# A change to a kernel

A Trainium2 kernel in raw Bass. Each change is traced through the code before it is run; then its result is given, and at the end why.

## The inputs

From the reference program:

~~~python
kernel_name = 'mk_vit_tower_d1_tok_img768_r4_5d4c5c'
~~~

The reference program's inputs, by name, type and shape:

~~~text
x: float32 [16, 3, 112, 112]
L0_tok_conv1_w: float32 [64, 3, 3, 3]
L0_tok_conv1_b: float32 [64]
L0_tok_gn1_g: float32 [64]
L0_tok_gn1_b: float32 [64]
L0_tok_rconv1_w: float32 [64, 64, 3, 3]
L0_tok_rconv1_b: float32 [64]
L0_tok_gn2_g: float32 [64]
L0_tok_gn2_b: float32 [64]
L0_tok_rconv2_w: float32 [64, 64, 3, 3]
L0_tok_rconv2_b: float32 [64]
L0_tok_proj_w: float32 [192, 64, 16, 16]
L0_tok_proj_b: float32 [192]
L0_tok_row_emb: float32 [256, 192]
L0_tok_col_emb: float32 [256, 192]
L0_attn_Wqkv: float32 [192, 576]
L0_attn_bqkv: float32 [576]
L0_attn_Wproj: float32 [192, 192]
L0_attn_bproj: float32 [192]
L0_ffn_gumbel_weights: float32 [3]
L0_ffn_n1l_g: float32 [192]
L0_ffn_n1l_b: float32 [192]
L0_ffn_n1s_g: float32 [192]
L0_ffn_n1s_b: float32 [192]
L0_ffn_w_qkv: float32 [192, 576]
L0_ffn_w_proj: float32 [192, 192]
L0_ffn_b_proj: float32 [192]
L0_ffn_n2l_g: float32 [192]
L0_ffn_n2l_b: float32 [192]
L0_ffn_n2s_g: float32 [192]
L0_ffn_n2s_b: float32 [192]
L0_ffn_w_fc1: float32 [192, 768]
L0_ffn_b_fc1: float32 [768]
L0_ffn_w_fc2: float32 [768, 192]
L0_ffn_b_fc2: float32 [192]
~~~

## The kernel

This version passes the check below. Parts that the changes do not touch are left out, as marked.

~~~python
import concourse.bass as bass
from concourse import mybir
from contextlib import ExitStack
import numpy as np
F32, F16 = mybir.dt.float32, mybir.dt.float16
ALU, ACT = mybir.AluOpType, mybir.ActivationFunctionType
B, C, P, CH, E = 16, 3, 16, 64, 192
HP = 7
ROWS = B * HP
NPAT = ROWS * HP
SL, WD = 9, 18
PAD = SL * WD
HALF = 8 * P
U = 8
Q = 4
UNITS = NPAT // U
GU = 14
GROUPS = UNITS // GU
# ... lines 19 to 23 left out
WS = 64.0
EPS = 1e-5
TR = 55
DENSE = SL * P
NCH = 6
# ... lines 29 to 32 left out
class Chain:
    def __init__(self, eng, sem, base):
        self.eng, self.sem, self.at = eng, sem, base
    def did(self, ins):
        ins.then_inc(self.sem, 1)
        self.at = self.at + 1
    def wait(self):
        self.eng.wait_ge(self.sem, self.at)
def build_front(nc, a, emb, xs, ts, wrd):
    scr = nc.dram_tensor("x_planes", (12, PLANE), F16)
    wlod = nc.dram_tensor("w_lo", (128, HALF * E), F16)
    with ExitStack() as ctx:
        def sb(name, shape, dt=F32):
            return ctx.enter_context(nc.sbuf_tensor("sb_" + name, shape, dt))
        def sem(name):
            return ctx.enter_context(nc.semaphore(name))
# ... lines 49 to 54 left out
        ghl = [sb(f"ghl_{i}", [128, 2, U * PAD], F16) for i in range(2)]
        g2f = sb("g2f", [128, U, HALF])
        im = [sb(f"im_{i}", [KC, U * PAD], F16) for i in range(2)]
        rws = sb("rws", [128, 2, 6, 128], F16)
        w1s = sb("w1s", [KC, 128], F16)
        grp = sb("grp", [128, 128])
        par = sb("par", [128, 7])
        N1, N2 = (0, 1), (2, 3)
# ... lines 63 to 84 stand in the diff
        xhl = b0[0:ROWS, n:n + 12 * 7 * PAD].rearrange("p (q n) -> p q n", q=12)
        n += 12 * 7 * PAD
        fws = b0[:, n:n + 1536].rearrange("p (h t m) -> p h t m", h=2, t=6)
# ... lines 88 to 104 left out
        rc = [[ctx.enter_context(nc.psum_tensor(f"rc{i}{q}", [128, 512], F32)) for q in range(2)] for i in range(2)]
        c1 = [ctx.enter_context(nc.psum_tensor(f"c1_{q}", [128, 512], F32)) for q in range(2)]
        pj = ctx.enter_context(nc.psum_tensor("pj", [128, 512], F32))
        st = ctx.enter_context(nc.psum_tensor("st", [128, 512], F32))
        s_wld, s_xld, s_wprep, s_w1s = sem("weights_loaded"), sem("x_loaded"), sem("weights_prepared"), sem("w1_placed")
        s_cst, s_xvar, s_xstd, s_xz, s_xhl, s_xch = (sem("constants"), sem("x_var"), sem("x_std"), sem("x_zeroed"),
# ... lines 111 to 121 left out
        s_ms, s_st, s_rd = ([sem(f"{n}{s}") for s in (1, 2)] for n in ("moments", "group_means", "means_read"))
        s_dch, s_pch, s_sh = ([sem(f"{n}{s}") for s in (1, 2)] for n in ("dve_chain", "pool_chain", "affine"))
# ... lines 124 to 130 stand in the diff
            group(0, 0, True)
            with eng.Fori(0, (GROUPS - 1) // 2) as i:
# ... lines 133 to 139 left out
        def _(sp):
# ... lines 141 to 145 left out
            sp.dma_start(grp[:, :], a["grp"]).then_inc(s_wld, 16)
            def load_proj(n, p):
                sp.dma_start(stage[p], a["proj"][:, bass.ds(n * (U * DENSE), U * DENSE)]).then_inc(s_pld[p], 16)
# ... lines 149 to 167 left out
            for c in range(C):
                sp.dma_start(xs.rearrange("(r w) (c n) -> r c w n", w=7, c=C)[:, c], xt[:, c]).then_inc(s_scr, 16)
# ... lines 170 to 194 left out
            sp.dma_start(wlod.ap(), b1[:, 0:HALF * E]).then_inc(s_wst, 16)
            sp.sem_inc(s_emb, 16)
            def load_chunk(g, c):
                sp.wait_ge(s_pc, (g - 1) * NCH + c + 1)
                sp.dma_start(wlo[:, c % 2, 0:CHN[c], :].rearrange("p n e -> p (n e)"),
                             wlod.ap()[:, CHS[c] * E:(CHS[c] + CHN[c]) * E]).then_inc(s_wch[c % 2], 16)
            def group(g, b, first):
                if not first:
                    sp.wait_ge(s_wst, 16)
                for j in range(GU // 2):
# ... lines 205 to 208 left out
                    if not first and j < NCH:
                        load_chunk(g, j)
                if not first:
# ... lines 212 to 252 stand in the diff
                w = wide[s]
                ch = Chain(pool, s_pch[stage_], n * 6)
                mean, sq, (t1, t2, t3, t4, t5) = mst[s][:, 0, :], mst[s][:, 1, :], (tmp[s][:, k, :] for k in range(5))
                bias, gam, bet = (wid[:, stage_, k, 0:w] for k in range(3))
                pool.wait_ge(s_rd[stage_], n + 2)
                ch.did(gp.tensor_tensor(t1, mean, mean, ALU.mult))
                ch.did(gp.tensor_tensor(t2, mean, bias, ALU.subtract))
                ch.wait()
                ch.did(gp.tensor_tensor(t3, sq, t1, ALU.subtract))
                ch.wait()
                ch.did(gp.tensor_tensor(t5, t3, half_neg[:, 0:w], ALU.pow))
                ch.wait()
                ch.did(gp.tensor_tensor(gsc[s][:, :], t5, gam, ALU.mult))
                ch.wait()
                ch.did(gp.tensor_tensor(t4, t2, gsc[s][:, :], ALU.mult))
                ch.wait()
                gp.tensor_tensor(gsh[s][:, :], bet, t4, ALU.subtract).then_inc(s_sh[stage_], 1)
# ... lines 270 to 282 left out
        def _(act):
            def fold_step(i, p, first):
                n = 2 * i + p
                for q in range(2):
                    act.wait_ge(s_fold, 2 * n + q + 1)
                    nc.scalar.activation(whi[:, :, bass.ds(n * U + q * Q, Q)].rearrange("p n e -> p e n"),
                                         rc[p][q][:, :].rearrange("p (e n) -> p e n", e=Q),
                                         ACT.Copy, scale=1.0 / WS).then_inc(s_whi, 1)
# ... lines 291 to 293 left out
                for k, bank in enumerate((c1[0], c1[1], pj)):
                    nc.scalar.activation(tev[p][:, :, 3 * P * k:3 * P * (k + 1)],
                                         bank[0:TR, 0:384].rearrange("p (e n) -> p e n", e=U),
                                         ACT.Copy, scale=1.0 / (WS * WS)).then_inc(s_tev, 1)
# ... lines 298 to 303 left out
            def gelu1(k, q, guard=True):
                act.wait_ge(s_sh[0], k + 1)
                if guard:
                    act.wait_ge(s_sp1, k - 1)
                for m in range(Q):
                    ins = nc.scalar.activation(g1f[:, q * Q + m, :], c1[q][:, m * HALF:(m + 1) * HALF], ACT.Gelu,
                                               bias=gsh[q][:, m:m + 1], scale=gsc[q][:, m:m + 1])
                ins.then_inc(s_g1, 1)
# ... lines 312 to 321 left out
            def gelu2_at(u, q, p):
                s = N2[p]
                act.wait_ge(s_sh[1], u + 1)
                act.wait_ge(s_sp2, 2 * u + q + 1)
                for m in range(Q):
                    ins = nc.scalar.activation(g2f[:, q * Q + m, :], rc[p][q][:, m * HALF:(m + 1) * HALF], ACT.Gelu,
                                               bias=gsh[s][:, q * Q + m:q * Q + m + 1],
                                               scale=gsc[s][:, q * Q + m:q * Q + m + 1])
                ins.then_inc(s_g2, 1)
# ... lines 331 to 337 left out
        def _(pe):
# ... lines 339 to 349 left out
            def run(gen, count=None):
                last = None
                for k, last in enumerate(gen):
                    if count is not None and k + 1 == count:
                        break
                return last
            def fold_step(i, p, first):
                n = 2 * i + p
                pe.wait_ge(s_psp, 2 * n + 2)
                for q in range(2):
                    if not first:
                        pe.wait_ge(s_wlo, 2 * (n - 2) + q + 1)
                    run(bands(rc[p][q][:, :], fws, ghl[p], q)).then_inc(s_fold, 1)
# ... lines 363 to 376 left out
            def conv1(q, p):
                v = im[p][:, :].rearrange("p (g r w) -> p g r w", g=U, r=SL)
                nc.tensor.matmul(c1[q][:, :], w1s[:, :], v[:, q * Q:q * Q + Q, 0:8, 0:P], start=True, stop=True)
                nc.tensor.matmul(c1[q][0:CH, :].rearrange("p (g n) -> p g n", g=Q)[:, :, 0:P], w1s[:, 0:CH],
                                 v[:, q * Q:q * Q + Q, 8, 0:P], start=True, stop=True).then_inc(s_c1, 1)
            def means(stage_, s, n, other):
# ... lines 383 to 391 stand in the diff
                    yield nc.tensor.matmul(pj[0:G, 0:E], g2[:, b, 0, :, n], whi[:, n, :], start=(n == 0), stop=False)
                    yield nc.tensor.matmul(pj[0:G, 0:E], g2[:, b, 0, :, n], wlo[:, c % 2, n - CHS[c], :], start=False, stop=False)
                    yield nc.tensor.matmul(pj[0:G, 0:E], g2[:, b, 1, :, n], whi[:, n, :], start=False, stop=(n == HALF - 1))
            def chunk_waits(g, c):
                if c == 0:
                    pe.wait_ge(s_sp2, 2 * GU * g + 2)
                    pe.wait_ge(s_pjr, g)
                pe.wait_ge(s_wch[c % 2], 16 * ((NCH // 2) * (g - 1) + c // 2 + 1))
            def emit(u, q, p, g, b, first, im_count, s_idx=None):
                k2 = not (first and p == 0)
                pe.wait_ge(s_sp1, 2 * u + q + 1)
                pe.wait_ge(s_g2, 2 * u + q + 1)
                conv = bands(rc[p][q][:, :], rws, ghl[p], q)
# ... lines 405 to 412 left out
                means(0, N1[q], 2 * u + q + 2, u - (q == 0) if k2 else 0)
                last = run(proj)
                if last is not None and part == 3:
                    last.then_inc(s_pj if c == NCH - 1 else s_pc, 1)
                    if c == NCH - 1:
                        pe.sem_inc(s_pc, 1)
                run(conv, 4)
                if q == 1:
# ... lines 421 to 426 stand in the diff
            def group0(g, b, first):
                def pair(u0, j, first):
# ... lines 429 to 455 left out
            for c in range(NCH):
                chunk_waits(GROUPS, c)
                last = run(project(0, CHS[c], CHS[c] + CHN[c]))
                last.then_inc(s_pj if c == NCH - 1 else s_pc, 1)
        @block.vector
        def _(dve):
# ... lines 462 to 465 left out
            v.tensor_tensor(tst32[:, TR - 1:TR], par[:, 0:1], par[:, 6:7], ALU.add).then_inc(s_wprep, 1)
            dve.wait_ge(s_wprep, 1)
            n = 1
            for src, dst in ((rst32, rws), (fst32, fws), (tst32, tws), (w1st32, w1hl)):
                hi, lo = (dst[:, k].rearrange("p a b -> p (a b)") if len(dst.shape) == 4 else dst[:, k, :] for k in range(2))
                v.tensor_scalar(hi, src, WS, None, ALU.mult).then_inc(s_wprep, 1)
                dve.wait_ge(s_wprep, n + 1)
                v.scalar_tensor_tensor(lo, src, WS, hi, ALU.mult, ALU.subtract).then_inc(s_wprep, 1)
                n += 2
            assert n == W1_READY == W_READY
            def proj_split(i, p, first):
# ... lines 477 to 482 left out
                v.tensor_scalar(hi, src, WS, None, ALU.mult).then_inc(s_psp, 1)
                dve.wait_ge(s_psp, 2 * n + 1)
                v.scalar_tensor_tensor(lo, src, WS, hi, ALU.mult, ALU.subtract).then_inc(s_psp, 1)
# ... lines 486 to 501 left out
            for k in range(21):
                ins = v.bn_aggr(xmv[:, k, :], x6[:, k, :])
            ins.then_inc(s_xhl, 1)
            dve.wait_ge(s_xhl, 1)
            v.tensor_scalar(xsd[:, 0, :], xmv[:, :, 1], 256.0 / 255.0, None, ALU.mult).then_inc(s_xvar, 1)
# ... lines 507 to 513 left out
            v.tensor_scalar(xsd[:, 2, :], xsd[:, 1, :], 1e-6, float(P) ** 0.5, ALU.add, ALU.mult).then_inc(s_xvar, 1)
# ... lines 515 to 517 left out
            for k in range(21):
                t = xt[:, k // 7, k % 7, :]
                v.tensor_scalar(t, t, xmv[:, k, 0:1], xsd[:, 0, k:k + 1], ALU.subtract, ALU.mult).then_inc(s_xch, 1)
# ... lines 521 to 523 left out
            for q in range(6):
                c, pr = q // 2, q % 2
                src = xt[:, c].rearrange("p w (r k j) -> p w r k j", k=2, j=P)[:, :, :, pr, :]
# ... lines 527 to 529 left out
                dve.wait_ge(s_xhl, 2 * q + 2)
                v.tensor_tensor(dst[1], src, dst[0], ALU.subtract).then_inc(s_xhl, 1)
            with dve.Fori(2, FU // 2 - 1) as i:
# ... lines 533 to 540 stand in the diff
                    v.tensor_scalar(wid[:, s, k, :], one, 0.0, par[:, 3 * s + k:3 * s + k + 1], ALU.mult, ALU.add)
            v.tensor_scalar(par[:, 0:1], par[:, 0:1], WS, None, ALU.mult).then_inc(s_wid, 1)
            v.tensor_scalar(par[:, 3:4], par[:, 3:4], WS, None, ALU.mult).then_inc(s_wid, 1)
            dve.wait_ge(s_wid, 2)
            for s in range(2):
                ins = v.tensor_scalar(wid[:, s, 0, :], one, 0.0, par[:, 3 * s:3 * s + 1], ALU.mult, ALU.add)
            ins.then_inc(s_padz, 1)
# ... lines 548 to 550 left out
            v.sem_inc(s_rd[0], 1)
            v.sem_inc(s_rd[1], 1)
            v.sem_inc(s_pjr, 1)
            v.sem_inc(s_sp2, 2)
            def channel_stats(stage_, s, n0, src, at):
                for m in range(Q):
                    v.bn_stats(bn6[s][:, at + m, :], src[:, m * HALF:(m + 1) * HALF]).then_inc(s_dch[stage_], 1)
            def moments(stage_, s, n0):
                ch = Chain(dve, s_dch[stage_], n0)
# ... lines 560 to 574 stand in the diff
                hi, lo = (ghl[p][:, h, :].rearrange("p (g r w) -> p g r w", g=U, r=SL)[:, q * Q:q * Q + Q, :, 1:17]
                          for h in range(2))
                parts = ((slice(0, 128), slice(1, 8), slice(1, 8)), (slice(0, 64), slice(8, 9), slice(0, 1)),
                         (slice(64, 128), slice(0, 1), slice(0, 1)))
                for half, to, at in parts:
                    ins = v.tensor_copy(hi[half, :, to, :], src[half, :, at, :])
                ins.then_inc(s_sp1h, 1)
                dve.wait_ge(s_sp1h, k + 1)
                for half, to, at in parts:
                    ins = v.tensor_tensor(lo[half, :, to, :], src[half, :, at, :], hi[half, :, to, :], ALU.subtract)
                ins.then_inc(s_sp1, 1)
            def split2(k, q, buf, slot):
                dve.wait_ge(s_g2, k + 5)
                src = g2f[:, q * Q:q * Q + Q, :]
# ... lines 589 to 591 left out
                v.tensor_tensor(lo, src, hi, ALU.subtract).then_inc(s_sp2, 1)
            def group(g, b, first):
                def slot(u, q, p, j, head, first):
                    k = 2 * u + q
# ... lines 596 to 602 stand in the diff
                            channel_stats(1, N2[p], None, rc[p][0], 0)
                        else:
                            channel_stats(1, N2[1 - p], None, rc[1 - p][1], Q)
# ... lines 606 to 612 stand in the diff
                               (2 * GU + 2 * p + q - 3) * Q if old else j * U * 2 + (2 * p + q - 3) * Q)
                    if q == 0 and n2:
                        read_means(1, N2[1 - p], u - 1)
# ... lines 616 to 624 left out
            def tokens(g):
                dve.wait_ge(s_pj, g + 2)
                dve.wait_ge(s_emb, 16 * g + 16)
                v.tensor_scalar(tok[:, :], pj[0:G, 0:E], 1.0 / WS, None, ALU.mult).then_inc(s_pjr, 1)
            dve.wait_ge(s_c1, 2)
            channel_stats(0, 0, None, c1[0], 0)
# ... lines 631 to 637 stand in the diff
            group(0, 0, True)
            dve.wait_ge(s_wst, 16)
            with dve.Fori(0, (GROUPS - 1) // 2) as i:
                group(2 * i + 1, 1, False)
                tokens(2 * i)
                group(2 * i + 2, 0, False)
                tokens(2 * i + 1)
# ... lines 645 to 659 stand in the diff
                            d = py - ky + 1
# ... lines 661 to 676 stand in the diff
NT = 8
TI = HP * HP
NH, HS = 12, 16
HID = 4 * E
HC = E // 2
HT = NH // 2
NTOK = NT * 128
LOWEST = float(np.finfo(np.float32).min)
def build_tail(nc, a, emb, xs, wrd, out):
    with ExitStack() as ctx:
        def sb(name, shape, dt=F32):
            return ctx.enter_context(nc.sbuf_tensor("tl_" + name, shape, dt))
        def sem(name):
            return ctx.enter_context(nc.semaphore("t_" + name))
        ident = sb("ident", [128, 128])
        ones = sb("ones", [1, 128])
# ... lines 693 to 697 left out
        wr = sb("wr", [HC, 2, C * P * P + 1])
        wrT = sb("wrT", [128, 6, E])
        brow = sb("brow", [1, 5, E])
# ... lines 701 to 704 left out
        xst = sb("xst", [128, NT, C * P * P])
# ... lines 706 to 709 left out
        st6 = sb("st6", [128, NT, 6])
        mv = sb("mv", [128, NT, 2])
# ... lines 712 to 717 stand in the diff
        pr = [sb(f"pr{i}", [128, NH, 64]) for i in range(2)]
        mx = [sb(f"mx{i}", [128, NH]) for i in range(2)]
# ... lines 720 to 722 left out
        y = sb("y", [128, E])
        yT = sb("yT", [HC, 2, 128])
# ... lines 725 to 731 stand in the diff
        w2 = sb("w2", [128, 6, E])
        w2v = sb("w2v", [128, 3, 6, E])
        gw = sb("gw", [128, 3])
        hid = [big[:, i * 3072:(i + 1) * 3072].rearrange("p (j n) -> p j n", j=6) for i in range(2)]
        bank = [ctx.enter_context(nc.psum_tensor(f"bank{i}", [128, 512], F32)) for i in range(8)]
# ... lines 737 to 741 left out
        wrt_p, wrt_c = sem("wrT_psum"), sem("wrT_copied")
        AX = mybir.AxisListType
# ... lines 744 to 750 stand in the diff
        y_p, y_c, yt_p, yt_c, o_p, o_c = (sem("y_psum"), sem("y_done"), sem("yT_psum"), sem("yT_copied"),
                                          sem("o_psum"), sem("o_added"))
# ... lines 753 to 755 left out
        def _(sp):
# ... lines 757 to 759 left out
            sp.dma_start(wr[:, :, :], wrd.rearrange("(e p) n -> p e n", e=2)).then_inc(d_tl, 16)
# ... lines 761 to 797 left out
        def _(pool):
            nc.gpsimd.memset(khalf[:, :], -0.5).then_inc(zer, 1)
            nc.gpsimd.memset(ones[:, :], 1.0).then_inc(zer, 1)
# ... lines 801 to 803 left out
            nc.gpsimd.memset(vt[:, :, :, :], 0.0).then_inc(vz, 1)
# ... lines 805 to 807 left out
            def kblocks(at, t):
# ... lines 809 to 812 left out
                for i in range(2):
                    for k in range(2):
                        src = qkT[:, 2 + k, t * 128 + 64 * i:t * 128 + 64 * i + TI]
                        ins = nc.gpsimd.tensor_tensor(
                            kb[n % 2][:, i, k, :, :], src.unsqueeze(1).broadcast_to((HC, HT, TI)),
                            hmask[:, :].unsqueeze(2).broadcast_to((HC, HT, TI)), ALU.mult)
                ins.then_inc(kb_r, 1)
# ... lines 820 to 832 left out
        def _(act):
# ... lines 834 to 888 left out
            act.wait_ge(vz, 1)
# ... lines 890 to 904 left out
        def _(pe):
            mm = nc.tensor.matmul
# ... lines 907 to 932 left out
            for t in range(NT):
# ... lines 934 to 936 left out
                if t >= 4:
                    pe.wait_ge(tk_c, t - 3)
# ... lines 939 to 943 left out
            def transposed(n, m):
                for t in range(NT):
                    pe.wait_ge(ln_x[m], t + 1)
                    if t >= 4:
                        pe.wait_ge(ln_tc, 2 * (n * NT + t - 4) + 2)
# ... lines 949 to 952 left out
            def attention(at, n_tc):
                w = wqkv[at]
                pe.wait_ge(ln_tc, n_tc)
                for m in range(4):
                    for hf in range(2):
# ... lines 958 to 960 left out
                        for k in range(2):
                            last = mm(bank[4 + n % 4][0:HC, :], w[:, k, m * HC:(m + 1) * HC],
                                      xT[:, k, 512 * hf:512 * hf + 512], start=(k == 0), stop=(k == 1))
                        last.then_inc(qk_p, 1)
# ... lines 965 to 983 stand in the diff
                    pe.wait_ge(kb_r, n + 1)
                    if n >= 2:
                        pe.wait_ge(sc_r, n - 1)
                    for k in range(2):
                        for i in range(2):
                            last = mm(bank[2 * (n % 2) + k][64 * i:64 * i + 64, 0:HT * TI],
# ... lines 990 to 996 left out
                for t in range(NT + 1):
# ... lines 998 to 1024 left out
                    if t >= 1:
                        pe.wait_ge(yt_c, n)
                        small = at == 1 and t - 1 >= NT // 2
                        wp = wpr[at + small]
                        o = bank[7][:, 256:256 + E]
                        mm(o, ones[:, :], brow[:, 1 + at + small, :], start=True, stop=False)
                        for k in range(2):
# ... lines 1032 to 1038 stand in the diff
            attention(1, 4 * NT)
            transposed(2, 3)
            pe.wait_ge(ln_tc, 6 * NT)
# ... lines 1042 to 1072 left out
        def _(dve):
            v = nc.vector
            count = [0]
            def link(ins):
# ... lines 1077 to 1082 stand in the diff
                v.tensor_scalar(ve[:, t:t + 1], mv[:, t, 1:2], EPS, None, ALU.add).then_inc(ln_v[n], 1)
            def normed(n, t, x, dst):
                dve.wait_ge(ln_r[n], t + 1)
                v.tensor_scalar(dst[:, t, :], x[:, t, :], mv[:, t, 0:1], rs[:, t:t + 1], ALU.subtract,
                                ALU.mult).then_inc(ln_x[n], 1)
            dve.wait_ge(d_w, 16 * NW)
            dve.wait_ge(wrt_p, 4)
            v.tensor_tensor(brow[:, 0, :], bank[3][0:1, 0:E], pjb[:, :], ALU.add).then_inc(wprep, 1)
            def token(t):
                dve.wait_ge(tk_p, t + 1)
                v.tensor_tensor(h[:, t, :], bank[4 + t % 4][:, 0:E], embt[:, t, :], ALU.add).then_inc(tk_c, 1)
                dve.wait_ge(tk_c, t + 1)
# ... lines 1095 to 1098 left out
            for k in range(NT // 2):
                dve.wait_ge(d_x[k], 64 + 64 * (k == NT // 2 - 1))
                tiles = embt[:, 2 * k:2 * k + 2, :]
                for m in range(2):
                    link(v.tensor_tensor(tiles, tiles, pos[:, m, :].unsqueeze(1).broadcast_to((128, 2, E)), ALU.add))
                for t in (2 * k, 2 * k + 1):
# ... lines 1105 to 1110 stand in the diff
            for i, c in enumerate((E, E // 2, E // 3)):
                link(v.tensor_scalar(mrow[:, 0:c], mrow[:, 0:c], gw[0:1, i:i + 1], None, ALU.add))
            link(v.tensor_tensor(brow[:, 3, :], brow[:, 2, :], mrow[:, :], ALU.mult))
            link(v.tensor_tensor(brow2[:, 1, :], brow2[:, 0, :], mrow[:, :], ALU.mult))
            link(v.tensor_scalar(wpr[2][:, :, :], wpr[1][:, :, :], gw[0:HC, 0:1], None, ALU.mult))
            for i, c in ((1, HC), (2, E // 3)):
                link(v.scalar_tensor_tensor(wpr[2][0:c, 0, 0:c], wpr[1][0:c, 0, 0:c], gw[0:c, i:i + 1],
                                            wpr[2][0:c, 0, 0:c], ALU.mult, ALU.add))
            v.sem_inc(prp, 1)
            def attention(at, x):
                def soft(t):
# ... lines 1122 to 1128 left out
                    if at == 0:
                        for k in range(2):
                            ins = v.tensor_tensor(p[:, heads[k], 0:TI], src[k],
# ... lines 1132 to 1134 left out
                    for k in range(2):
                        ins = v.tensor_reduce(m[:, heads[k]], src[k], AX.X, ALU.max)
                    link(ins)
                    for k in range(2):
                        ins = v.tensor_tensor(p[:, heads[k], 0:TI], src[k],
                                              m[:, heads[k]].unsqueeze(2).broadcast_to((128, HT, TI)), ALU.subtract)
                    ins.then_inc(sc_r, 1)
                soft(0)
                soft(1)
                for t in range(NT + 1):
# ... lines 1145 to 1152 left out
                    if t < NT:
                        dve.wait_ge(y_p, n + 1)
                        dve.wait_ge(dch, count[0])
                        v.tensor_tensor(y[:, :].rearrange("p (a b) -> p a b", a=NH),
                                        bank[6][:, 0:E].rearrange("p (a b) -> p a b", a=NH),
                                        ri[n % 2][:, :].unsqueeze(2).broadcast_to((128, NH, HS)), ALU.mult).then_inc(y_c, 1)
                    if t >= 1:
                        dve.wait_ge(o_p, n)
                        v.tensor_tensor(x[:, t - 1, :], x[:, t - 1, :], bank[7][:, 256:256 + E], ALU.add).then_inc(o_c, 1)
                        dve.wait_ge(o_c, n)
                        norms(at, t - 1)
            def norms(at, t):
# ... lines 1165 to 1173 left out
                else:
                    if t < NT:
                        variance(3, t, x2)
                    if 1 <= t <= NT:
                        normed(3, t - 1, x2, xn)
                        ins = v.tensor_tensor(h[:, t - 1, :], h[:, t - 1, :], x2[:, t - 1, :], ALU.add)
                        if t == NT:
                            link(ins)
# ... lines 1182 to 1187 stand in the diff
                for t in range(4):
                    dve.wait_ge(m_p, t + 1 if half == 0 else 12 + t + 1)
                    n = 4 * half + t
                    v.tensor_tensor(h[:, n, :], h[:, n, :], bank[4 + t][:, 0:E], ALU.add).then_inc(m_c, 1)
def build_program(nc, a, out):
    emb = nc.dram_tensor("scratch_emb", (NPAT, E), F32).ap()
    xs = nc.dram_tensor("scratch_x", (NPAT, C * P * P), F32).ap()
    ts = nc.dram_tensor("scratch_fold", (E, TR, SL * P), F32).ap()
    wrd = nc.dram_tensor("scratch_residual", (E, C * P * P + 1), F32).ap()
    build_front(nc, a, emb, xs, ts, wrd)
    build_tail(nc, a, emb, xs, wrd, out)
def layout(inp):
# ... lines 1200 to 1213 left out
    for half in range(2):
# ... lines 1215 to 1238 left out
    at = []
# ... lines 1240 to 1243 left out
    pos = np.zeros((2, 64, 2, E), tokp["row_emb"].dtype)
    for r in range(HP):
        for c in range(HP):
            pos[:, r * HP + c, 0], pos[:, r * HP + c, 1] = tokp["row_emb"][at[r]], tokp["col_emb"][at[c]]
    o["pos"] = pos.reshape(128, 2, E)
# ... lines 1249 to 1255 stand in the diff
    o["lnp"] = np.stack(ln, 1).reshape(2, HC, 8).transpose(1, 0, 2)
    o["w1"], o["w2"] = f["w_fc1"], f["w_fc2"]
    o["b1"] = f["b_fc1"].reshape(6, 128).T
    o["b2"] = f["b_fc2"][None]
    o["gw"] = np.tile(f["gumbel_weights"], (128, 1))
    o["brow"] = np.stack([inp["L0_attn_bproj"], f["b_proj"]])[None]
# ... lines 1262 to 1277 left out
~~~

## The check

Each version is built for the chip and then run in the instruction-level simulator with its race detector on. The run must end, and the outputs must be finite and agree with the reference within bounds. A version can fail by a data race, a semaphore race, a deadlock, NaN or inf, wrong values, a read of memory that it has not written, or a refusal by the build. The simulator fills memory that was never written with NaN and refuses most reads of bytes that still belong to an earlier tile.

## Change 1, to the kernel above

~~~diff
--- before.py
+++ after.py
@@ -63,22 +63,23 @@
         wide = (Q, Q, U, U)
         bn6 = [sb(f"bn6_{s}", [128, w, 6]) for s, w in enumerate(wide)]
         ms = [sb(f"ms_{s}", [128, 2, w, 2]) for s, w in enumerate(wide)]
+        msq = [sb(f"msq_{s}", [128, w, 2]) for s, w in enumerate(wide)]
         mst = [sb(f"mst_{s}", [128, 2, w]) for s, w in enumerate(wide)]
         tmp = [sb(f"tmp_{s}", [128, 5, w]) for s, w in enumerate(wide)]
         gsc = [sb(f"gsc_{s}", [128, w]) for s, w in enumerate(wide)]
         gsh = [sb(f"gsh_{s}", [128, w]) for s, w in enumerate(wide)]
         wid = sb("wid", [128, 2, 3, U])
-        eps = sb("eps", [128, 2, U])
+        zeros = sb("zeros", [128, U])
         half_neg = sb("half_neg", [128, U])
         half_pos = sb("half_pos", [128, 21])
         tok = sb("tok", [G, E])
         COL = TR // C * DENSE
         b1f = arena[0:E // 2, 1, :].bitcast(F32)
-        tc_ = [b1f[:, i * 2 * COL:(i + 1) * 2 * COL].rearrange("p (e t n) -> p e t n", e=2, n=DENSE) for i in range(2)]
-        n = 4 * COL
-        wr = b1f[:, n:n + 2 * (C * P * P + 1)].rearrange("p (e n) -> p e n", e=2)
-        n += 2 * (C * P * P + 1)
-        tbias = b1f[:, n:n + 2 * DENSE].rearrange("p (e n) -> p e n", e=2)
+        NTC = 5
+        tc_ = [b1f[:, i * COL:(i + 1) * COL].rearrange("p (t n) -> p t n", n=DENSE) for i in range(NTC)]
+        tbias = b1f[:, NTC * COL:NTC * COL + 2 * DENSE].rearrange("p (e n) -> p e n", e=2)
+        WR = C * P * P
+        wr = [f32q[0:E // 2, 0:WR + 1], g2f[0:E // 2, :, :].rearrange("p a b -> p (a b)")[:, 0:WR + 1]]
         b0, b1 = arena[:, 0, :], arena[:, 1, :]
         n = 2 * C * 7 * 256
         xt = b0[0:ROWS, 0:n].bitcast(F32).rearrange("p (c w n) -> p c w n", c=C, w=7)
@@ -124,7 +125,7 @@
         s_g1, s_sp1h, s_sp1 = sem("gelu1_done"), sem("split1_hi"), sem("split1_done")
         s_g2, s_sp2h, s_sp2 = sem("gelu2_done"), sem("split2_hi"), sem("split2_done")
         s_pc, s_pj, s_pjr, s_emb = sem("chunk_used"), sem("projected"), sem("tokens_out"), sem("emb_stored")
-        s_tc, s_tb = [sem(f"fold_colour{i}") for i in range(2)], sem("fold_bias")
+        s_tc, s_tb = [sem(f"fold_colour{i}") for i in range(NTC)], sem("fold_bias")
         s_tcd, s_wz, s_wr = sem("colour_summed"), sem("wr_sums"), sem("wr_stored")
         block = ctx.enter_context(nc.Block())
         def over_groups(eng, group):
@@ -212,41 +213,44 @@
                     sp.wait_ge(s_pjr, g + 1)
                     sp.dma_start(emb[bass.ds((g - 1) * G, G), :], tok[:, :]).then_inc(s_emb, 16)
             over_groups(sp, group)
-            def load_colour(c):
-                for e in range(2):
-                    for half in range(2):
-                        n = 27 * half + 9 * c
-                        sp.dma_start(tc_[c % 2][:, e, 9 * half:9 * half + 9, :].rearrange("p t n -> p (t n)"),
-                                     ts[e * (E // 2):(e + 1) * (E // 2), n:n + 9, :].rearrange("e t n -> e (t n)")
-                                     ).then_inc(s_tc[c % 2], 16)
+            def load_colour(m):
+                c, e = m // 2, m % 2
+                for half in range(2):
+                    n = 27 * half + 9 * c
+                    sp.dma_start(tc_[m % NTC][:, 9 * half:9 * half + 9, :].rearrange("p t n -> p (t n)"),
+                                 ts[e * (E // 2):(e + 1) * (E // 2), n:n + 9, :].rearrange("e t n -> e (t n)")
+                                 ).then_inc(s_tc[m % NTC], 16)
             sp.wait_ge(s_ts[0], 16 * (FU // 2))
             sp.wait_ge(s_ts[1], 16 * (FU // 2))
             load_chunk(GROUPS, 0)
             load_chunk(GROUPS, 1)
             for e in range(2):
                 sp.dma_start(tbias[:, e, :], ts[e * (E // 2):(e + 1) * (E // 2), TR - 1, :]).then_inc(s_tb, 16)
-            load_colour(0)
-            load_colour(1)
-            for c in range(2, NCH):
+            for m in range(4):
+                load_colour(m)
+            load_chunk(GROUPS, 2)
+            load_colour(4)
+            load_chunk(GROUPS, 3)
+            sp.wait_ge(s_tcd, 1)
+            load_colour(5)
+            for c in range(4, NCH):
                 load_chunk(GROUPS, c)
-            sp.wait_ge(s_tcd, 1)
-            load_colour(2)
             sp.wait_ge(s_tcd, C)
-            sp.dma_start(wrd.rearrange("(e p) n -> p e n", e=2), wr).then_inc(s_wr, 16)
+            for e in range(2):
+                sp.dma_start(wrd[e * (E // 2):(e + 1) * (E // 2), :], wr[e]).then_inc(s_wr, 16)
             sp.wait_ge(s_pjr, GROUPS + 1)
             sp.dma_start(emb[(GROUPS - 1) * G:NPAT, :], tok[:, :]).then_inc(s_emb, 16)
             sp.wait_ge(s_emb, 16 * GROUPS + 16)
-            sp.wait_ge(s_wr, 16)
+            sp.wait_ge(s_wr, 32)
         @block.gpsimd
         def _(pool):
             gp = nc.gpsimd
             gp.memset(half_neg[:, :], -0.5).then_inc(s_cst, 1)
             gp.memset(half_pos[:, :], 0.5).then_inc(s_cst, 1)
-            gp.memset(eps[:, 0, :], 0.0).then_inc(s_cst, 1)
-            gp.memset(eps[:, 1, :], EPS * WS * WS).then_inc(s_cst, 1)
+            gp.memset(zeros[:, :], 0.0).then_inc(s_cst, 1)
             gp.memset(zt, 0.0).then_inc(s_zero, 1)
             gp.memset(xhl.bitcast(F32), 0.0).then_inc(s_xz, 1)
-            pool.wait_ge(s_cst, 4)
+            pool.wait_ge(s_cst, 3)
             pool.wait_ge(s_xvar, 1)
             gp.tensor_tensor(xsd[:, 1, :], xsd[:, 0, :], half_pos[0:ROWS, :], ALU.pow).then_inc(s_xstd, 1)
             def norm(stage_, s, n):
@@ -383,9 +387,8 @@
                 pe.wait_ge(s_ms[stage_], n + 1)
                 pe.wait_ge(s_rd[stage_], n + 1)
                 pe.wait_ge(s_rd[1 - stage_], other + 1)
-                for k in range(2):
-                    last = nc.tensor.matmul(st[:, 0:2 * wide[s]], grp[:, :], ms[s][:, :, :, k], start=(k == 0), stop=(k == 1))
-                last.then_inc(s_st[stage_], 1)
+                nc.tensor.matmul(st[:, 0:4 * wide[s]], grp[:, :], ms[s][:, :, :, :].rearrange("p a b k -> p (a b k)"),
+                                 start=True, stop=True).then_inc(s_st[stage_], 1)
             def project(b, n0, n1):
                 for n in range(n0, n1):
                     c = max(k for k in range(NCH) if CHS[k] <= n)
@@ -421,6 +424,7 @@
                     pe.wait_ge(s_im[p], im_count)
                 pe.wait_ge(s_g1, 2 * u + q + 2)
                 conv1(1 - q, 1 - p if q == 0 else p)
+                run(conv, 3)
                 if q == 0 and k2:
                     means(1, N2[1 - p], u - 1, 2 * u + q + 3)
                 run(conv).then_inc(s_rc, 1)
@@ -533,8 +537,8 @@
                 fold_pair(i)
             for p in range(2):
                 w_lo(FU // 2 - 1, p)
-            one = eps[:, 0, :]
-            dve.wait_ge(s_cst, 4)
+            one = zeros[:, :]
+            dve.wait_ge(s_cst, 3)
             for s in range(2):
                 v.tensor_scalar(wid[:, s, 0, :], one, 0.0, par[:, 3 * s:3 * s + 1], ALU.mult, ALU.add)
                 for k in (1, 2):
@@ -560,15 +564,15 @@
                 ch.wait()
                 b6 = bn6[s][:, :, :].rearrange("p g (e k) -> p g e k", e=2)
                 ch.did(v.tensor_scalar(ms[s][:, 0, :, :], b6[:, :, :, 1], par[:, 3 * stage_:3 * stage_ + 1], None, ALU.add))
+                ch.did(v.tensor_scalar(ms[s][:, 1, :, :], b6[:, :, :, 2], 2.0 / HALF, EPS * WS * WS, ALU.mult, ALU.add))
+                dve.wait_ge(s_dch[stage_], ch.at - 1)
+                ch.did(v.tensor_tensor(msq[s][:, :, :], ms[s][:, 0, :, :], ms[s][:, 0, :, :], ALU.mult))
                 ch.wait()
-                ch.did(v.tensor_tensor(ms[s][:, 1, :, :], ms[s][:, 0, :, :], ms[s][:, 0, :, :], ALU.mult))
-                ch.wait()
-                v.scalar_tensor_tensor(ms[s][:, 1, :, :], b6[:, :, :, 2], 2.0 / HALF, ms[s][:, 1, :, :], ALU.mult,
-                                       ALU.add).then_inc(s_ms[stage_], 1)
+                v.tensor_tensor(ms[s][:, 1, :, :], ms[s][:, 1, :, :], msq[s][:, :, :], ALU.add).then_inc(s_ms[stage_], 1)
             def read_means(stage_, s, n):
                 dve.wait_ge(s_st[stage_], n + 1)
-                v.tensor_tensor(mst[s][:, :, :], st[:, 0:2 * wide[s]].rearrange("p (a b) -> p a b", a=2),
-                                eps[:, :, 0:wide[s]], ALU.add).then_inc(s_rd[stage_], 1)
+                v.tensor_reduce(mst[s][:, :, :], st[:, 0:4 * wide[s]].rearrange("p (a b k) -> p a b k", a=2, k=2),
+                                mybir.AxisListType.X, ALU.add).then_inc(s_rd[stage_], 1)
             def split1(k, q, p):
                 dve.wait_ge(s_g1, k + 1)
                 src = g1f[:, q * Q:q * Q + Q, :].rearrange("p g (r w) -> p g r w", w=P)
@@ -596,7 +600,7 @@
                     n2 = not (first and p == 0 and q == 0)
                     dve.wait_ge(s_c1, k + 4)
                     channel_stats(0, N1[q], None, c1[q], 0)
-                    moments(0, N1[q], 6 * (k + 2) + 4)
+                    moments(0, N1[q], 7 * (k + 2) + 4)
                     if n2:
                         dve.wait_ge(s_rc, k)
                         if q == 1:
@@ -606,7 +610,7 @@
                     read_means(0, N1[q], k + 2)
                     split1(k + 1, 1 - q, p if q == 0 else 1 - p)
                     if q == 0 and n2:
-                        moments(1, N2[1 - p], 10 * (u - 1) + 8)
+                        moments(1, N2[1 - p], 11 * (u - 1) + 8)
                     if not (first and p == 0) and not (first and p == 1 and q == 0):
                         old = head and 2 * p + q < 3
                         split2(k - 3, 1 - q, 1 - b if old else b,
@@ -631,7 +635,7 @@
             moments(0, 0, 4)
             dve.wait_ge(s_c1, 3)
             channel_stats(0, 1, None, c1[1], 0)
-            moments(0, 1, 10)
+            moments(0, 1, 11)
             read_means(0, 0, 0)
             read_means(0, 1, 1)
             split1(0, 0, 0)
@@ -645,15 +649,19 @@
             K = 2 * UNITS
             dve.wait_ge(s_rc, K)
             channel_stats(1, N2[1], None, rc[1][1], Q)
-            moments(1, N2[1], 10 * (UNITS - 1) + 8)
+            moments(1, N2[1], 11 * (UNITS - 1) + 8)
             read_means(1, N2[1], UNITS - 1)
             for k in (K - 3, K - 2, K - 1):
                 split2(k, k % 2, 0, (2 * GU + k - K) * Q)
             dve.wait_ge(s_pj, GROUPS)
-            v.memset(wr, 0.0).then_inc(s_wz, 1)
-            n = 1
+            dve.wait_ge(s_sp1, K + 1)
+            dve.wait_ge(s_sp2, K + 2)
+            for e in range(2):
+                v.memset(wr[e], 0.0).then_inc(s_wz, 1)
+            n = 2
             for c in range(C):
-                dve.wait_ge(s_tc[c % 2], 16 * 4 * (c // 2 + 1))
+                for m in (2 * c, 2 * c + 1):
+                    dve.wait_ge(s_tc[m % NTC], 32 * (m // NTC + 1))
                 for ky in range(3):
                     for kx in range(3):
                         for py in range(2):
@@ -661,16 +669,17 @@
                             half, off = (0, (d + 1) // 2) if d % 2 else (1, d // 2)
                             lo, hi = max(0, kx - 1), min(P, P + kx - 1)
                             for e in range(2):
-                                T = tc_[c % 2][:, e].rearrange("p t (s x) -> p t s x", x=P)
-                                o = wr[:, e, c * P * P:(c + 1) * P * P].rearrange("p (r k x) -> p r k x", k=2, x=P)
+                                T = tc_[(2 * c + e) % NTC].rearrange("p t (s x) -> p t s x", x=P)
+                                o = wr[e][:, c * P * P:(c + 1) * P * P].rearrange("p (r k x) -> p r k x", k=2, x=P)
                                 o = o[:, :, py, lo:hi]
-                                dve.wait_ge(s_wz, max(1, n - 1))
+                                dve.wait_ge(s_wz, n - 1)
                                 v.tensor_tensor(o, o, T[:, 9 * half + 3 * ky + kx, off:off + 8, lo - kx + 1:hi - kx + 1],
                                                 ALU.add).then_inc(s_wz, 1)
                                 n += 1
                 if c == 0:
                     dve.wait_ge(s_tb, 32)
-                    v.tensor_reduce(wr[:, :, C * P * P:], tbias[:, :, :].unsqueeze(2), mybir.AxisListType.X, ALU.add)
+                    for e in range(2):
+                        v.tensor_reduce(wr[e][:, WR:WR + 1], tbias[:, e, :], mybir.AxisListType.X, ALU.add)
                 dve.wait_ge(s_wz, n)
                 v.sem_inc(s_tcd, 1)
             tokens(GROUPS - 1)
@@ -712,6 +721,7 @@
         ve = sb("ve", [128, NT])
         rs = sb("rs", [128, NT])
         xT = sb("xT", [HC, 2, NTOK])
+        xTs = sb("xTs", [HC, 2, NTOK])
         qkT = big[0:HC, 6144:6144 + 4 * NTOK].rearrange("p (m n) -> p m n", m=4)
         vt = big[:, 10240:10240 + 2 * NT * E].rearrange("p (i j n) -> p i j n", j=HT, n=2 * HS)
         kb = [sb(f"kb{i}", [HC, 2, 2, HT, TI]) for i in range(2)]
@@ -725,7 +735,7 @@
         wqkv = [sb(f"wqkv{i}", [HC, 2, 3 * E]) for i in range(2)]
         wpr = [sb(f"wpr{i}", [HC, 2, E]) for i in range(3)]
         qb = sb("qb", [HC, 4])
-        vb = sb("vb", [1, E])
+        vb = sb("vb", [HC, 2])
         lnp = sb("lnp", [HC, 2, 8])
         w1 = sb("w1", [HC, 2, HID])
         b1 = sb("b1", [128, 6])
@@ -744,7 +754,8 @@
         xt_p, xt_c, tk_p, tk_c = sem("xT_psum"), sem("xT_copied"), sem("tok_psum"), sem("tok_done")
         ln_v, ln_r, ln_x = ([sem(f"{n}{k}") for k in range(4)] for n in ("ln_var", "ln_rstd", "ln_x"))
         ln_tp, ln_tc = sem("ln_t_psum"), sem("ln_t_copied")
-        vz, prp = sem("values_zeroed"), sem("gated_weights")
+        vz, prp, xch = sem("values_zeroed"), sem("gated_weights"), sem("images_exchanged")
+        vbp, vbd = sem("value_bias_psum"), sem("value_bias_added")
         qk_p, qk_c, v_p, v_c = sem("qk_psum"), sem("qk_copied"), sem("v_psum"), sem("v_copied")
         kb_r, sc_p, sc_r, ex, pt_p, pt_c = (sem("kblocks"), sem("scores"), sem("scores_shifted"), sem("exp"),
                                            sem("pT_psum"), sem("pT_copied"))
@@ -965,19 +976,12 @@
                 for i in range(NT):
                     if i >= 4:
                         pe.wait_ge(v_c, 3 * (NT * at + i - 3))
-                    o = bank[i % 4][:, 0:E]
-                    for k in range(2):
-                        last = mm(o, xT[:, k, i * 128:(i + 1) * 128], w[:, k, 2 * E:3 * E], start=(k == 0),
-                                  stop=(at == 1 and k == 1))
-                    if at == 0:
-                        last = mm(o, ones[:, :], vb[:, :], start=False, stop=True)
-                    for s in range(2):
-                        o = bank[i % 4][64 * s:64 * s + 64, E:2 * E]
+                    if i == 0:
+                        pe.wait_ge(xch, at + 1)
+                    for m, x in enumerate((xT, xTs)):
                         for k in range(2):
-                            last = mm(o, xT[:, k, i * 128 + 64 * (1 - s):i * 128 + 64 * (1 - s) + 64],
-                                      w[:, k, 2 * E:3 * E], start=(k == 0), stop=(at == 1 and k == 1))
-                        if at == 0:
-                            last = mm(o, ones[:, 0:64], vb[:, :], start=False, stop=True)
+                            last = mm(bank[i % 4][:, m * E:(m + 1) * E], x[:, k, i * 128:(i + 1) * 128],
+                                      w[:, k, 2 * E:3 * E], start=(k == 0), stop=(k == 1))
                     last.then_inc(v_p, 1)
                 def scores(t):
                     n = at * NT + t
@@ -1032,7 +1036,12 @@
                             last = mm(o, yT[:, k, :], wp[:, k, :], start=False, stop=(k == 1))
                         last.then_inc(o_p, 1)
             pe.wait_ge(d_wb, 16 * NWB)
+            pe.wait_ge(tk_c, NT)
+            for k in range(2):
+                last = mm(bank[7][0:1, 0:E], vb[:, k:k + 1], wpr[0][:, k, :], start=(k == 0), stop=(k == 1))
+            last.then_inc(vbp, 1)
             transposed(0, 0)
+            pe.wait_ge(vbd, 1)
             attention(0, 2 * NT)
             transposed(1, 2)
             pe.wait_ge(prp, 1)
@@ -1077,6 +1086,12 @@
                 count[0] += 1
                 ins.then_inc(dch, 1)
                 dve.wait_ge(dch, count[0])
+            def exchange(at):
+                dve.wait_ge(ln_tc, 2 * NT * (at + 1))
+                a4, b4 = (t[:, :, :].rearrange("p k (t i n) -> p (k t) i n", i=2, n=64) for t in (xTs, xT))
+                for i in range(2):
+                    ins = v.tensor_copy(a4[:, :, i, :], b4[:, :, 1 - i, :])
+                ins.then_inc(xch, 1)
             def variance(n, t, x):
                 link(v.bn_stats(st6[:, t, :], x[:, t, :]))
                 link(v.bn_aggr(mv[:, t, :], st6[:, t, :]))
@@ -1105,6 +1120,9 @@
                     token(t)
             normed(0, NT - 1, h, xn)
             dve.wait_ge(d_wb, 16 * NWB)
+            dve.wait_ge(vbp, 1)
+            v.tensor_tensor(brow[:, 1, :], brow[:, 1, :], bank[7][0:1, 0:E], ALU.add).then_inc(vbd, 1)
+            exchange(0)
             for i in range(3):
                 v.tensor_scalar(w2v[:, i, :, :], w2[:, :, :], gw[:, i:i + 1], None, ALU.mult)
             link(v.memset(mrow[:, :], 0.0))
@@ -1182,6 +1200,7 @@
             attention(0, h)
             norms(0, NT)
             norms(0, NT + 1)
+            exchange(1)
             attention(1, x2)
             norms(1, NT)
             for half in range(2):
@@ -1249,7 +1268,7 @@
     o["proj_b"] = tokp["proj_b"][None]
     o["wqkv1"], o["wproj1"] = inp["L0_attn_Wqkv"], inp["L0_attn_Wproj"]
     o["qkb"] = inp["L0_attn_bqkv"][:2 * E].reshape(4, HC).T
-    o["vb"] = inp["L0_attn_bqkv"][2 * E:][None]
+    o["vb"] = inp["L0_attn_bqkv"][2 * E:].reshape(2, HC).T
     f = {k[7:]: v for k, v in inp.items() if k.startswith("L0_ffn_")}
     o["wqkv2"], o["wproj2"] = f["w_qkv"], f["w_proj"]
     ln = [f[k] for k in ("n1l_g", "n1l_b", "n1s_g", "n1s_b", "n2l_g", "n2l_b", "n2s_g", "n2s_b")]
~~~

### Trace

1. Hunks in order.
- Allocation: adds `msq`; `eps` becomes `zeros`; `tc_` becomes five buffers of `COL` in `b1f`; `tbias` follows; `wr` moves to `f32q` and `g2f`.
- `s_tc` grows to five semaphores.
- SP tail: `load_colour(m)` per (c, e), reordered among `load_chunk`; two `wrd` stores; `s_wr` 32.
- Pool: three `s_cst` increments.
- `means`: one matmul into `st[:, 0:4*wide]`.
- `emit`: adds `run(conv, 3)`.
- DVE setup: `zeros`, `s_cst` 3.
- `moments`: three chain steps; `read_means` becomes a `tensor_reduce`.
- `s_dch` bases 7(k+2)+4, 11(u-1)+8, 11.
- DVE tail: new waits, memsets of `wr[e]`, colour sums, bias reduce.
- Tail: `xTs`, `vb` as [HC, 2], semaphores `xch`, `vbp`, `vbd`; value matmuls; bias through `wpr[0]` into `bank[7]`; `exchange`; host layout.

2. Space in `b1f`. COL = 18·144 = 2592. Old use: 4·2592 + 1538 + 288 = 12194 floats. New: 12960 + 288 = 13248 floats, 26496 halves. `b0` already holds 10752 + 13608 + 1536 = 25896 halves plus unprinted parts, and the arena's allocation is left out, so the bound cannot be formed. `g2f` has 1024 floats a row, 769 are needed. The shape of `f32q` is left out.

3. `s_cst`: increments from `half_neg`, `half_pos`, `zeros`; both waits are 3. Consistent.

4. `s_dch` counts. Stage 0: four `bn_stats` plus three `did` = 7 per call. Call 0 base 4, ends at 7; call 1 base 11; slot k is call k+2, base 7(k+2)+4; k=0 gives 18 = 14+4. Stage 1: 8+3 = 11 per unit, base 11(u-1)+8. Inside, base 4: `ch.wait()` at 4; first `did` 5; second 6; `wait_ge(ch.at - 1)` = 5 covers `ms[:,0]` before the square; third 7; `ch.wait()` at 7 covers `ms[:,1]` and `msq` before the add. Is `msq` overwritten while the previous add reads it? The write follows waits on `bn_stats` increments issued after that add, and the PSUM page calls the VectorE queue strict FIFO. Is `ms[:,1]` written before the PE has read the last values? It is written at the same point as `ms[:,0]`, and `read_means` of the same s, waiting on `s_st`, precedes the next `moments` of that s on DVE (slot k reads N1[q] before slot k+2 writes it; stage 1 likewise within q == 0).

5. Values. Old: matmul sum over k of mean² + 2/128·M2, then + EPS·WS² once. New: EPS·WS² is added to each of the two k entries, passed through `grp`, summed over k. Old `mst[:,0]` is the mean formed as the sum over k of `grp` products, so `grp` columns sum to 1/2 and the two entries give EPS·WS² once. `st` width 32 ≤ 512; the reduce reads one PSUM input over innermost k and writes [128, 2, w]. The bank guards `s_rd`, `s_st` are untouched.

6. `run(conv, 3)`. After `run(conv, 4)` and 3 more, does the last `run(conv)` still yield an instruction? `rws` holds 2×6 weights, and hi/lo products take at least 6 taps × 2 terms; lines 405–412, which may consume more, are left out. `means` writes another bank, so the group in `rc` is undisturbed.

7. Colour loads. Each `load_colour` gives 32. c=0 waits `s_tc[0]`, `s_tc[1]` ≥ 32; c=1 buffers 2, 3; c=2: m=4 `s_tc[4]` ≥ 32, m=5 `s_tc[0]` ≥ 64. Reads use `(2c+e) % 5`: 0,1,2,3,4,0, matching. `load_colour(5)` overwrites buffer 0 after `s_tcd` ≥ 1, which follows `wait_ge(s_wz, n)`; it is issued only after DVE passed `s_tc[0]` ≥ 32, so that wait cannot be met by mixed increments. Buffer 4 spans floats 10368–12960, and `tbias` now starts at 12960; earlier users of `b1` include the `wlod` store (`s_wst`, waited in SP's groups) and unprinted ones. The loads follow `load_chunk(GROUPS, 1)`, whose `s_pc` wait means PE has issued the previous projection; SP's earlier `s_pjr` wait in its last group means PE has finished it. Deadlock? `load_chunk(GROUPS, 4)` now sits behind `s_tcd` ≥ 1. DVE reaches the first `s_tcd` after `s_pj` ≥ GROUPS; `tokens(g)` waits `s_pj` ≥ g+2, so the final projection gives GROUPS+1 and GROUPS is the one before it. Chunks 2 and 3 need only `s_sp2`, produced before the colour loop. No cycle.

8. `wr[e]` memsets. K = 196. `s_sp2` starts at 2 and `split2` runs for k=0..195, ending at 198 = K+2: all reads of `g2f` are complete, and the last `split2` waited on `s_g2` for the last gelu write. `s_sp1`: `split1(0)` plus `split1(k+1)` for k=0..195 is 197 = K+1; reachable. What `f32q` aliases is left out; the wait fits `g1f`, whose readers are those splits. `s_wz`: memsets give 1, 2; the first add (e=0) waits n−1 = 1, its memset; e=1 waits 2; the next e=0 add at n=4 waits 3, the earlier e=0 add. Each add waits for the previous one of its e.

9. Bias reduce. It writes column 768 of `wr[e]`, memset earlier and completed (`s_wz` ≥ 2 passed). It carries no increment; the store waits `s_tcd` ≥ 3, which follows waits on later DVE adds in the FIFO queue. In [96,144], out [96,1], axis X: shapes agree. The stores cover rows e·96.., as `(e p)` did; 2×16 = 32.

10. Value bias. Softmax rows sum to 1, so adding bv·Wproj to `brow[:,1]` equals the old bias. `vb[p,k]` = bv[96k+p]; lhsT [96,1], rhs [96,192], out [1,192]; `wpr[0][:,k,:]` is indexed as in the `yT` projection. The DMA of `vb` is left out; both sides changed shape together. Bank 7 carried token tiles 3 and 7 (`bank[4 + t % 4]`); `tk_c` ≥ 8 closes DVE's reads. PE then runs `transposed(0,0)` with no wait on `vbd`: does it write bank 7 while DVE reads it? Its banks are in lines 949–952, left out; the qk matmuls into `bank[4 + n % 4]` follow `wait_ge(vbd, 1)`, which also orders the `brow` read. DVE waits `d_wb` before updating `brow`. `vbp` needs only `tk_c` and `d_wb`; no cycle.

11. `exchange`. `ln_tc` ≥ 16, then 32, equal the `n_tc` waits of `attention`; `ln_x` increments precede both on DVE, if `norms(0, NT+1)` finishes `ln_x[2]`. `xTs` swaps 64-column halves, so out partitions 0–63 get tokens 64–127, as the old s-loop did. Second `start=True` in the bank clears bits after the first group has finished; data stays. `exchange(1)` overwrites `xTs` after DVE waited `o_p` of later PE matmuls; `transposed(1,2)` rewrites `xT` after PE passed `xch` ≥ 1 and `transposed(2,3)` after `xch` ≥ 2. `(k t)` merges since 1024 = 8·128.

12. Weighing. No printed line shows a fault. Open places rest on unprinted lines: banks of `transposed` against bank 7, the arena size, `f32q`, the length of `conv`. The riskiest new access is the memset into `g2f` and `f32q`, closed by `dve.wait_ge(s_sp2, K + 2)` and `s_sp1` ≥ K+1. The forecast is a pass.

Verdict before the run: it passes the check (chance of passing: 66 in 100).

### Result

The version passed the check.

## Why change 1 passed

A near version failed with a data race:

~~~text
RaceCondition: Single-core race (core 0)
WRITE(sb_g2f) without proper synchronization with prior op READ(sb_g2f) which is DVE instruction #4831, but this WRITE is only synchronized with DVE instructions through #4830.
Prior Instruction I-8421 : DVE TensorTensor wait:S[split2_hi]>=196 out=[dt.float16@sb_arena_set+28160:[[57344, 128], [1, 512]]] in=[dt.float32@sb_g2f_set+512:[[1024, 128], [1, 512]], dt.float16@sb_arena_set+13824:[[57344, 128], [1, 512]]] op=AluOpType.subtract  update:S[split2_done]++1
Current Instruction I-8424 : DVE Memset out=[dt.float32@sb_g2f_set:[[1024, 96], [1, 769]]] mode=Const constant=0  update:S[wr_sums]++1
~~~

From that version to this one (the hunks that bear on the fault; 10 others are left out):

~~~diff
--- before.py
+++ after.py
@@ -654,4 +655,6 @@
                 split2(k, k % 2, 0, (2 * GU + k - K) * Q)
             dve.wait_ge(s_pj, GROUPS)
+            dve.wait_ge(s_sp1, K + 1)
+            dve.wait_ge(s_sp2, K + 2)
             for e in range(2):
                 v.memset(wr[e], 0.0).then_inc(s_wz, 1)
~~~

The most exposed place is the new home of `wr`: `wr[1]` is a view of `g2f`, so `v.memset(wr[e], 0.0)` overwrites bytes that `split2` has just read.

The near version reached that memset with only `dve.wait_ge(s_pj, GROUPS)` before it. Its message names the pair. I-8421 is the `lo` subtraction of the last `split2`, reading `sb_g2f` from +512. I-8424 is the memset of 769 columns on 96 partitions, overlapping columns 512 to 768. The wait `split2_hi>=196` ordered DVE work through #4830 only, and the read is #4831.

The rule comes from the message: a memset of bytes that an earlier instruction of the same engine has read needs a wait or an explicit drain that covers that read, and queue order alone does not count. The Trainium skill's "VectorE: DVE Perf Modes" measures stale same-engine reads after writes. It does not say whether this write after a read harms a chip (not run).

`dve.wait_ge(s_sp2, K + 2)` closes it. K = 2·98 = 196, and the preset `v.sem_inc(s_sp2, 2)` plus 196 increments gives 198, reached only when that last subtraction completes. The wait on `s_sp1` is likely redundant, since every `split1` is issued before #4830. The kernel before the change needed neither wait, because `wr` lay in `b1f`.

The trace in hindsight. Step 8 decided it: 2 + 196 = 198 covers the last read of `g2f`.

Step 7 is false in "Chunks 2 and 3 need only `s_sp2`": `chunk_waits` also needs `s_pjr` ≥ 7 and `s_wch`. The preset 1 plus `tokens(0)` to `tokens(5)` gives 7 before the colour loop, so no cycle forms.

Steps 2, 5, 6, 7, 8, 10 and 11 rested on left-out lines or guesses: arena size, `grp`, the length of `conv`, what the `s_pc` wait of 38 covers (six projections give 36 by the printed lines), `f32q`, the banks of `transposed`, and where `norms` finishes `ln_x[2]`. The pass settles these in the simulator. The message's arena row of 57344 elements likely gives 28672 per half, above the 26496 needed.

To carry over. When a change moves a buffer onto another buffer's bytes, find the last reader of those bytes, even on the same engine, and check that a wait or an explicit drain before the first new write covers that read, presets included.
